# A change to a kernel

A Trainium2 kernel in Tile for eight cores. Each change is traced through the code before it is run; then its result is given, and at the end why.

## The inputs

From the reference program:

~~~python
kernel_name = 'mk_adj_ffn_d2_adj_r2_6b20e5'
~~~

The reference program's inputs, by name, type and shape, before any split over the cores:

~~~text
x: bfloat16 [16, 512, 256]
adj: bfloat16 [16, 512, 512]
L0_gnn_W1: bfloat16 [256, 256]
L0_gnn_b1: bfloat16 [256]
L0_gnn_W2: bfloat16 [256, 256]
L0_gnn_b2: bfloat16 [256]
L0_gnn_W3: bfloat16 [256, 256]
L0_gnn_b3: bfloat16 [256]
L0_ffn_Wr: bfloat16 [8, 256]
L0_ffn_br: bfloat16 [8]
L0_ffn_W1: bfloat16 [8, 256, 512]
L0_ffn_b1: bfloat16 [8, 512]
L0_ffn_W2: bfloat16 [8, 512, 256]
L0_ffn_b2: bfloat16 [8, 256]
L1_gnn_Wp: bfloat16 [8, 256, 32]
L1_gnn_bp: bfloat16 [8, 32]
L1_gnn_C: bfloat16 [8, 32, 32]
L1_ffn_gate_w: bfloat16 [64, 256]
L1_ffn_w1: bfloat16 [64, 256, 128]
L1_ffn_w3: bfloat16 [64, 256, 128]
L1_ffn_w2: bfloat16 [64, 128, 256]
L1_ffn_sw1: bfloat16 [256, 256]
L1_ffn_sw3: bfloat16 [256, 256]
L1_ffn_sw2: bfloat16 [256, 256]
~~~

## The kernel

This version passes the check below. Parts that the changes do not touch are left out, as marked.

~~~python
from collections import defaultdict
from contextlib import ExitStack
from itertools import chain
import concourse.bass as bass
import concourse.tile as tile
from concourse import mybir
from concourse.kernels.custom_comms.mesh import tile_mesh_allgather_device
F32 = mybir.dt.float32
BF16 = mybir.dt.bfloat16
I32 = mybir.dt.int32
ALU = mybir.AluOpType
ACT = mybir.ActivationFunctionType
AX = mybir.AxisListType
GROUPS = [list(range(8))]
MAGIC = 12582912.0
NBLK = 80
NSLOT = 64 * NBLK
UNITS = (4, 2)
DUMP = 100000.0
LAG = 6.0
def input_shard_spec():
    return {}
def kernel(tc, ins, outs):
# ... lines 24 to 26 left out
    with es:
        W = es.enter_context(tc.tile_pool(name="W", bufs=1))
        sb = es.enter_context(tc.tile_pool(name="sb", bufs=2))
        ps = es.enter_context(tc.tile_pool(name="ps", bufs=3, space=bass.MemoryType.PSUM))
        pS = es.enter_context(tc.tile_pool(name="pS", bufs=2, space=bass.MemoryType.PSUM))
        dr = es.enter_context(tc.tile_pool(name="dr", bufs=1, space=bass.MemoryType.DRAM))
        def psf(shape, name):
            return ps.tile(shape, F32, name=name, tag="g")
        def psb(shape, name):
            return ps.tile(shape, BF16, name=name, tag="g")
        xin, adjr = [], []
        for g in range(2):
            xi = W.tile([128, 4, 256], BF16, name=f"xin{g}")
            xin.append(xi)
        for g in range(2):
            ar = sb.tile([128, 8, 2, 256], BF16, name="every", bufs=2)
            adjr.append(ar[:, 0:4].rearrange("p a b c -> p a (b c)"))
        def load_x(g):
            nc.sync.dma_start(
                out=xin[g][:],
                in_=ins["x"][bass.ds(pid + 8 * g, 1), :, :].rearrange("o (t p) d -> p (o t) d", p=128),
            )
        def load_adj(g):
            nc.sync.dma_start(
                out=adjr[g],
                in_=ins["adj"][bass.ds(pid + 8 * g, 1), :, :].rearrange("o (t p) d -> p (o t) d", p=128),
            )
        load_x(0)
        load_adj(0)
        gW1 = W.tile([128, 2, 256], BF16, name="gW1")
        gW2 = W.tile([128, 2, 256], BF16, name="gW2")
        gW3 = W.tile([128, 2, 256], BF16, name="gW3")
        rows = W.tile([1, 520], BF16, name="rows")
        brow = W.tile([38, 128], BF16, name="brow")
        b2e = W.tile([8, 256], BF16, name="b2e")
        rin = W.tile([72, 256], BF16, name="rin")
        Wp = W.tile([128, 2, 256], BF16, name="Wp")
        Craw = W.tile([128, 2, 32], BF16, name="Craw")
        s13 = W.tile([128, 2, 2, 256], BF16, name="s13")
        s2 = W.tile([128, 2, 256], BF16, name="s2")
# ... lines 67 to 90 left out
        wcat = dr.tile([64, 3, 128, 256], BF16, name="wcat")
        pieces = [(4 * q, w) for q in range(16) for w in range(3)]
        def copy_weights(n):
            for _ in range(n):
                q, w = pieces.pop(0)
                src = ins["L1_ffn_" + ("w1", "w3", "w2")[w]][q : q + 4].rearrange("e a b -> e (a b)")
                last_c[:] = [nc.sync.dma_start(out=wcat[q : q + 4, w].rearrange("e p f -> e (p f)"), in_=src)]
        last_c = []
        copy_weights(13)
        identf = W.tile([128, 128], F32, name="identf")
# ... lines 101 to 105 left out
        ident = W.tile([128, 128], BF16, name="ident")
        nc.vector.tensor_copy(out=ident[:], in_=identf[:])
        ones = W.tile([128, 128], BF16, name="ones")
        nc.vector.memset(ones[:], 1.0)
        onesf = W.tile([128, 128], F32, name="onesf")
        nc.gpsimd.memset(onesf[:], 1.0)
        tri = W.tile([128, 128], BF16, name="tri")
# ... lines 113 to 116 left out
        hmask = W.tile([128, 4, 32], BF16, name="hmask")
# ... lines 118 to 125 left out
        iotp = W.tile([NBLK, 1], F32, name="iotp")
        nc.gpsimd.iota(iotp[:], pattern=[[0, 1]], base=0, channel_multiplier=1,
                       allow_small_or_imprecise_dtypes=True)
        rtri = W.tile([128, 8, 8], F32, name="rtri")
        nc.gpsimd.affine_select(
            out=rtri[:], in_=onesf[:, 0:64].rearrange("p (a b) -> p a b", a=8), compare_op=ALU.is_gt, fill=0.0,
            base=0, pattern=[[1, 8], [-1, 8]], channel_multiplier=0,
        )
        before = W.tile([128, 8], F32, name="before")
        nc.gpsimd.dma_start(out=before[:], in_=rtri[:, bass.ds(pid, 1), :].rearrange("p o r -> p (o r)"))
        iot8 = W.tile([128, 8], F32, name="iot8")
        nc.gpsimd.iota(iot8[:], pattern=[[1, 8]], base=0, channel_multiplier=0, allow_small_or_imprecise_dtypes=True)
        iotd = W.tile([128, 8], F32, name="iotd")
        nc.gpsimd.iota(iotd[:], pattern=[[128, 8]], base=0, channel_multiplier=1,
                       allow_small_or_imprecise_dtypes=True)
        nhalf = W.tile([128, 8], F32, name="nhalf")
        nc.gpsimd.memset(nhalf[:], -0.5)
        ebase = W.tile([128, 8], F32, name="ebase")
        nc.gpsimd.memset(ebase[:], 2.718281828459045)
        zero = W.tile([128, 512], BF16, name="zero")
        nc.vector.memset(zero[:], 0.0)
        scratch = [dr.tile([512 * UNITS[g] + 1024, 256], BF16, name=f"scr{g}") for g in range(2)]
        ybuf = [dr.tile([512 * UNITS[g], 256], BF16, name=f"yb{g}") for g in range(2)]
        scrf = dr.tile([NSLOT + 1024, 256], BF16, name="scrf")
        ybf = dr.tile([NSLOT, 256], BF16, name="ybf")
        def zero_fill(eng, buf, n):
            for i in range(0, n, 2560):
                m = min(2560, n - i)
                eng.dma_start(
                    out=buf[i : i + m, :].rearrange("(a p b) d -> p a (b d)", p=128, b=2),
                    in_=zero[:].unsqueeze(1).broadcast_to([128, m // 256, 512]),
                )
        pb = psb([128, 38], "pb")
        nc.tensor.transpose(pb[:], brow[:], ident[0:38, 0:38])
        bcol = W.tile([128, 38], F32, name="bcol")
        nc.vector.tensor_copy(out=bcol[:], in_=pb[:])
        b1col = W.tile([128, 8, 4], F32, name="b1col")
        nc.vector.tensor_copy(out=b1col[:], in_=pb[:, 4:36].rearrange("p (e k) -> p e k", e=8))
        pr = psb([128, 2, 72], "pr")
        for k in range(2):
            nc.tensor.transpose(pr[:, k, :], rin[:, k::2], ident[0:72, 0:72])
        rT = W.tile([128, 2, 72], BF16, name="rT")
        nc.vector.tensor_copy(out=rT[:], in_=pr[:])
        Cbd0 = W.tile([128, 2, 4, 32], BF16, name="Cbd0")
        for a in range(2):
            nc.vector.tensor_tensor(
                out=Cbd0[:, a], in0=hmask[:], in1=Craw[:, a, :].unsqueeze(1).broadcast_to([128, 4, 32]), op=ALU.mult
            )
        pc = psb([128, 2, 128], "pc")
        for a in range(2):
            nc.tensor.transpose(pc[:, a, :], Cbd0[:, a].rearrange("p a b -> p (a b)"), ident[:])
        Cbd = W.tile([128, 2, 128], BF16, name="Cbd")
        nc.vector.tensor_copy(out=Cbd[:], in_=pc[:])
        everyc = [W.tile([128, 8, 64], F32, name=f"everyc{g}") for g in range(2)]
        last_pow = []
        left = W.tile([128, 64], F32, name="left")
        def layernorm(x, g, pool=False):
            st = sb.tile([128, 4, 6], F32, name="lnst", tag="lnst")
            mv = sb.tile([128, 4, 2], F32, name="lnmv", tag="lnmv")
# ... lines 185 to 187 left out
            ve = sb.tile([128, 4], F32, name="lnve", tag="lnve")
            nc.vector.tensor_scalar(out=ve[:], in0=mv[:, :, 1], scalar1=1e-5, scalar2=None, op0=ALU.add)
            rs = sb.tile([128, 4], F32, name="lnrs", tag="lnrs")
            if pool:
                last_pow.append(nc.gpsimd.tensor_tensor(out=rs[:], in0=ve[:], in1=nhalf[:, 0:4], op=ALU.pow))
            else:
                nc.vector.tensor_scalar(
                    out=rs[:].bitcast(I32), in0=ve[:].bitcast(I32), scalar1=-0.5, scalar2=1597463007.0,
                    op0=ALU.mult, op1=ALU.add,
                )
                nc.vector.tensor_scalar(out=ve[:], in0=ve[:], scalar1=-0.5, scalar2=None, op0=ALU.mult)
                for _ in range(2):
                    sq = sb.tile([128, 4], F32, name="lnsq")
                    nc.vector.tensor_tensor(out=sq[:], in0=rs[:], in1=rs[:], op=ALU.mult)
                    nc.vector.tensor_tensor(out=sq[:], in0=sq[:], in1=ve[:], op=ALU.mult)
                    nc.vector.scalar_tensor_tensor(
                        out=rs[:], in0=sq[:], scalar=1.5, in1=rs[:], op0=ALU.add, op1=ALU.mult
                    )
            xn = sb.tile([128, 4, 256], BF16, name="xn", tag=f"xn{g}", bufs=1)
            for t in range(4):
                nc.vector.tensor_scalar(
                    out=xn[:, t], in0=x[:, t], scalar1=mv[:, t, 0:1], scalar2=rs[:, t : t + 1],
                    op0=ALU.subtract, op1=ALU.mult,
                )
            return xn
        def transp(xn, g, bufs=1):
            xT = sb.tile([128, 2, 512], BF16, name="xT", tag=f"xT{g}", bufs=bufs)
            pt = psb([128, 2, 512], "pt")
            for t in range(4):
                for k in range(2):
                    nc.tensor.transpose(pt[:, k, 128 * t : 128 * t + 128], xn[:, t, k::2], ident[:])
            nc.vector.tensor_copy(out=xT[:], in_=pt[:])
            return xT
        def graph(g):
            xT = transp(layernorm(xin[g], g, True), g)
            yield
            adjT = sb.tile([128, 4, 512], BF16, name="adjT", tag=f"adjT{g}", bufs=1)
            for h in range(2):
                pa = psb([128, 2, 512], "pa")
                for m in range(2):
                    for t in range(4):
                        mt = 2 * h + m
                        nc.tensor.transpose(
                            pa[:, m, 128 * t : 128 * t + 128], adjr[g][:, t, 128 * mt : 128 * mt + 128], ident[:]
                        )
                nc.scalar.copy(out=adjT[:, 2 * h : 2 * h + 2], in_=pa[:])
                yield
            x1 = sb.tile([128, 4, 256], F32, name="x1", tag=f"x1{g}", bufs=1)
            for li, (w, bi) in enumerate(((gW1, 0), (gW2, 2), (gW3, None))):
                sup = sb.tile([128, 4, 256], BF16, name="sup", tag=f"sup{g}", bufs=1)
# ... lines 238 to 247 left out
                if li < 2:
                    xT = sb.tile([128, 2, 512], BF16, name="xT", tag=f"xT{g}", bufs=1)
# ... lines 250 to 290 left out
            lg = sb.tile([128, 4, 8], F32, name="lg", tag=f"lg{g}", bufs=1)
            nc.vector.tensor_copy(out=lg[:], in_=pl[:])
            yield
            mx = sb.tile([128, 4, 8], F32, name="mx", tag=f"mx{g}", bufs=1)
            for t in range(4):
                nc.vector.max(out=mx[:, t], in_=lg[:, t])
            comb = sb.tile([128, 4, 8], F32, name="comb", tag=f"comb{g}", bufs=1)
            sel = sb.tile([128, 4, 8], BF16, name="sel")
# ... lines 299 to 306 left out
            act = sb.tile([128, 8], F32, name="act")
            nc.vector.tensor_reduce(out=act[:], in_=pn[:].rearrange("p t e -> p e t"), axis=AX.X, op=ALU.add)
            nc.vector.tensor_scalar(out=act[:], in0=act[:], scalar1=0.0, scalar2=None, op0=ALU.is_gt)
            cum = sb.tile([128, 8], F32, name="cum")
# ... lines 311 to 313 left out
            nact = sb.tile([1, 1], I32, name="nact", tag=f"nact{g}", bufs=1)
            nc.vector.tensor_copy(out=nact[:], in_=cum[0:1, 7:8])
            nc.vector.tensor_tensor(out=cum[:], in0=cum[:], in1=act[:], op=ALU.subtract)
            sel8 = sb.tile([128, 8, 8], F32, name="sel8", tag=f"sel8{g}", bufs=1)
# ... lines 318 to 324 left out
            eid = sb.tile([1, 8, 8], F32, name="eid")
# ... lines 326 to 328 left out
            eidf = sb.tile([1, 8], F32, name="eidf")
            nc.vector.tensor_reduce(out=eidf[:], in_=eid[:], axis=AX.X, op=ALU.add)
            eidi = sb.tile([1, 8], I32, name="eidi", tag=f"eidi{g}", bufs=1)
            nc.vector.tensor_copy(out=eidi[:], in_=eidf[:])
            yield
            df = sb.tile([128, 4, 8], F32, name="df")
# ... lines 335 to 337 left out
            th = sb.tile([128, 4, 8], F32, name="th")
            nc.scalar.activation(out=th[:], in_=df[:], func=ACT.Tanh, scale=0.5)
            dn = sb.tile([128, 4, 8], F32, name="dn")
            nc.vector.tensor_scalar(out=dn[:], in0=th[:], scalar1=1.0, scalar2=None, op0=ALU.add)
            nc.vector.reciprocal(out=dn[:], in_=dn[:])
            ex = sb.tile([128, 4, 8], F32, name="ex")
            nc.vector.tensor_scalar(out=ex[:], in0=dn[:], scalar1=2.0, scalar2=-1.0, op0=ALU.mult, op1=ALU.add)
            sm = sb.tile([128, 4], F32, name="sm")
# ... lines 346 to 352 left out
            combj = sb.tile([128, 8, 4], F32, name="combj", tag=f"combj{g}", bufs=1)
            prod = sb.tile([128, 8, 4, 8], F32, name="prod", bufs=1)
# ... lines 355 to 365 left out
            combT = sb.tile([8, 512], BF16, name="combT", tag=f"combT{g}", bufs=1)
# ... lines 367 to 378 left out
            def experts(js):
# ... lines 380 to 382 left out
                for j, er in zip(js, ers):
                    rare = js[0] > 0
                    ew = sb.tile([128, 2, 1024], BF16, name="ew", tag="ewr" if rare else "ew", bufs=1 if rare else 4)
                    eb = sb.tile([128, 4], F32, name="eb", tag="ebr" if rare else "eb", bufs=1 if rare else 4)
# ... lines 387 to 401 left out
                for j in js:
                    ew, eb = wl[j]
                    hT = [
                        sb.tile([128, 512], BF16, name="hT", tag="hTr" if rare else "hT", bufs=4 if rare else 6)
# ... lines 406 to 446 left out
            XpT = sb.tile([128, 2, 512], BF16, name="XpT", bufs=1)
            XcT = sb.tile([128, 2, 512], BF16, name="XcT", bufs=1)
            XpR = sb.tile([128, 4, 256], BF16, name="XpR", bufs=1)
            def project(a):
                pp = psf([128, 512], "ppT" + "ab"[g])
                for k in range(2):
# ... lines 453 to 463 left out
            for h in range(2):
                pp = psf([128, 2, 256], "ppR" + "ab"[g])
                for t in range(2):
                    n = 2 * h + t
                    for k in range(2):
                        nc.tensor.matmul(
                            pp[:, t], xT[:, k, 128 * n : 128 * n + 128], Wp[:, k], start=(k == 0), stop=False
                        )
                    nc.tensor.matmul(pp[:, t], ones[0:1, :], rows[:, 256:512], start=False, stop=True)
                nc.scalar.copy(out=XpR[:, 2 * h : 2 * h + 2], in_=pp[:])
                yield
            yield from project(1)
            x3 = x2
            for a in range(2):
                pav = ps.tile([128, 4, 128], F32, name="pav", bufs=1)
                nc.tensor.matmul(
                    pav[:].rearrange("p a b -> p (a b)"), zero[0:1, 0:128], zero[0:1, :], start=True, stop=False
                )
                for mt in range(4):
                    for hp in range(2):
                        pS_ = pS.tile([128, 2, 512], F32, name="pS")
                        for hh in range(2):
                            h4 = 2 * hp + hh
                            r = slice(32 * h4, 32 * h4 + 32)
                            nc.tensor.matmul(
                                pS_[:, hh], XpT[r, a, 128 * mt : 128 * mt + 128], XcT[r, a], start=True, stop=True,
                                tile_position=(32 * h4, 0),
                            )
                        sm_ = sb.tile([128, 2, 512], BF16, name="sm_")
                        nc.vector.tensor_tensor(
                            out=sm_[:], in0=pS_[:], in1=adjT[:, mt].unsqueeze(1).broadcast_to([128, 2, 512]),
                            op=ALU.mult,
                        )
                        at = sb.tile([128, 2, 512], BF16, name="at")
# ... lines 498 to 511 left out
            yield 'gnn'
            xn = layernorm(x3, g)
            xT = transp(xn, g)
            yield
            pl = psf([128, 4, 64], "pl2" + "ab"[g])
# ... lines 517 to 521 left out
            lg = sb.tile([128, 4, 64], F32, name="lg2", bufs=1)
            nc.vector.tensor_copy(out=lg[:], in_=pl[:])
            yield
            mx = sb.tile([128, 4, 8], F32, name="mx2", tag=f"mx2{g}", bufs=1)
            for t in range(4):
                nc.vector.max(out=mx[:, t], in_=lg[:, t])
            oh = sb.tile([128, 2, 4, 64], BF16, name="oh", tag=f"oh{g}", bufs=1)
            for k in range(2):
                nc.vector.tensor_tensor(
                    out=oh[:, k], in0=lg[:], in1=mx[:, :, k : k + 1].broadcast_to([128, 4, 64]), op=ALU.is_equal
                )
            ohs = sb.tile([128, 4, 64], BF16, name="ohs", tag=f"ohs{g}", bufs=1)
# ... lines 534 to 536 left out
            for t in range(4):
                nc.tensor.matmul(pp[:, t], tri[:], ohs[:, t], start=True, stop=(t == 0))
                for u in range(t):
                    nc.tensor.matmul(pp[:, t], ones[:], ohs[:, u], start=False, stop=(u == t - 1))
            for t in range(4):
                nc.tensor.matmul(pp[:, 4], ones[:], ohs[:, t], start=(t == 0), stop=(t == 3))
            pos = sb.tile([128, 5, 64], F32, name="pos", tag=f"pos{g}", bufs=1)
# ... lines 544 to 546 left out
            tile_mesh_allgather_device(
                tc, everyc[g][:], tot, "R p f -> S p R f", replica_groups=GROUPS, stream="counts"
            )
            yield "m1"
            gsum = sb.tile([128, 8, 64], F32, name="gsum", bufs=1)
            gs = nc.vector.tensor_tensor(
                out=gsum[:], in0=everyc[g][:], in1=before[:].unsqueeze(2).broadcast_to([128, 8, 64]), op=ALU.mult
            )
            behind("hr", gs)
            goff = sb.tile([128, 64], F32, name="goff", bufs=1)
            nc.vector.tensor_reduce(out=goff[:], in_=gsum[:].rearrange("p r e -> p e r"), axis=AX.X, op=ALU.add)
            nval = sb.tile([128, 64], F32, name="nval", tag=f"nval{g}", bufs=1)
            if g == 0:
                nc.vector.tensor_scalar(
                    out=nval[:], in0=goff[:], scalar1=-1.0, scalar2=512.0, op0=ALU.mult, op1=ALU.add
                )
            else:
                nc.vector.tensor_tensor(out=nval[:], in0=left[:], in1=goff[:], op=ALU.subtract)
            nc.vector.scalar_tensor_tensor(
                out=nval[:], in0=nval[:], scalar=0.0, in1=tot, op0=ALU.max, op1=ALU.min
            )
            nbk = sb.tile([128, 64], F32, name="nbk", tag=f"nbk{g}", bufs=1)
# ... lines 569 to 572 left out
            bend = sb.tile([128, 64], F32, name="bend", tag=f"bend{g}", bufs=1)
# ... lines 574 to 576 left out
            cmp = sb.tile([NBLK, 64], F32, name="cmp", bufs=1)
            nc.vector.tensor_scalar(out=cmp[:], in0=bend[0:NBLK, :], scalar1=iotp[:], scalar2=None, op0=ALU.is_le)
            ebk = sb.tile([NBLK, 1], F32, name="ebk")
# ... lines 580 to 584 left out
            ebi = sb.tile([1, NBLK], I32, name="ebi", tag=f"ebi{g}", bufs=1)
            nc.vector.tensor_scalar(out=ebi[:], in0=pe[:], scalar1=63.0, scalar2=None, op0=ALU.min)
            yield
            base = sb.tile([128, 64], F32, name="base")
            nc.vector.tensor_tensor(out=base[:], in0=bend[:], in1=nbk[:], op=ALU.subtract)
            nc.vector.tensor_scalar(out=base[:], in0=base[:], scalar1=64.0, scalar2=None, op0=ALU.mult)
            sl = sb.tile([128, 4, 64], F32, name="sl", bufs=1)
# ... lines 592 to 600 left out
            slk = sb.tile([128, 8], F32, name="slk", tag=f"slk{g}", bufs=1)
            tmp = sb.tile([128, 2, 4, 64], F32, name="tmp", bufs=1)
# ... lines 603 to 609 left out
            def scatter(buf, lim):
                far = sb.tile([128, 8], F32, name="far")
                nc.vector.tensor_scalar(out=far[:], in0=iotd[:], scalar1=float(lim), scalar2=None, op0=ALU.add)
                inn = sb.tile([128, 8], F32, name="inn")
                nc.vector.tensor_scalar(out=inn[:], in0=slk[:], scalar1=float(lim), scalar2=None, op0=ALU.is_lt)
                dst = sb.tile([128, 8], F32, name="dst")
                nc.vector.tensor_tensor(out=dst[:], in0=slk[:], in1=far[:], op=ALU.subtract)
                nc.vector.tensor_tensor(out=dst[:], in0=dst[:], in1=inn[:], op=ALU.mult)
                sli = sb.tile([128, 8], I32, name="sli", tag=f"sli{g}", bufs=1)
                nc.vector.tensor_tensor(out=sli[:], in0=dst[:], in1=far[:], op=ALU.add)
                prev_sc = []
                for k in range(2):
                    for t in range(4):
                        sc = nc.gpsimd.indirect_dma_start(
                            out=buf[:, :],
                            out_offset=bass.IndirectOffsetOnAxis(ap=sli[:, 4 * k + t : 4 * k + t + 1], axis=0),
                            in_=xn[:, t],
                            in_offset=None,
                        )
                        for p in prev_sc:
                            tc.declare_no_dep(sc.ins, p, reason="scatters write distinct slots")
                        prev_sc.append(sc.ins)
                slm = sb.tile([128, 8], I32, name="slm", tag=f"slm{g}", bufs=1)
                nc.vector.tensor_scalar(out=slm[:], in0=slk[:], scalar1=float(lim - 1), scalar2=None, op0=ALU.min)
                return slm
            lim = 512 * UNITS[g]
            slm = scatter(scratch[g], lim)
            if g == 0:
                nc.vector.tensor_reduce(
                    out=left[:], in_=everyc[0][:].rearrange("p r e -> p e r"), axis=AX.X, op=ALU.add
                )
                nc.vector.tensor_scalar(
# ... lines 642 to 644 left out
            def load_w(u):
                wov = sb.tile([128, 8, 768], BF16, name="wov", bufs=3)
                for q in range(2):
                    b = 8 * u + 4 * q
                    _, ers = nc.values_load_multi_w_load_instructions(
                        ebi[0:1, b : b + 4], engines=[mybir.EngineType.SP], min_val=0, max_val=63
                    )
                    for j in range(4):
                        last_w.append(
                            nc.sync.dma_start(
                                out=wov[:, 4 * q + j, :].rearrange("p (w f) -> p w f", w=3),
                                in_=wcat[bass.ds(ers[j], 1)].rearrange("o w p f -> p (o w) f"),
                            )
                        )
                return wov
            def load_x(u, src):
                xs = sb.tile([128, 4, 256], BF16, name="xs", bufs=3)
                nc.sync.dma_start(
                    out=xs[:], in_=src[512 * u : 512 * u + 512, :].rearrange("(b p) d -> p b d", p=128)
                )
                return xs
            def hidden(wov, sT):
                p13 = pS.tile([128, 2, 512], F32, name="pS")
                for j in range(8):
                    for w in range(2):
                        for k in range(2):
                            nc.tensor.matmul(
                                p13[:, w, 64 * j : 64 * j + 64],
                                wov[:, j, 256 * w + 128 * k : 256 * w + 128 * k + 128],
                                sT[:, k, 64 * j : 64 * j + 64],
                                start=(k == 0), stop=(k == 1),
                            )
                hr = sb.tile([128, 512], BF16, name="hr")
                marks["hr"].append(swiglu(p13[:, 0], p13[:, 1], hr[:]))
                return hr
            def outrows(u, wov, hr, dst):
                yr = sb.tile([128, 4, 256], BF16, name="yr", bufs=2)
                for h in range(2):
                    py = psf([128, 2, 256], "pyr" + "ab"[g])
                    for t in range(2):
                        for q in range(2):
                            j = 4 * h + 2 * t + q
                            yo = nc.tensor.matmul(
                                py[64 * q : 64 * q + 64, t], hr[:, 64 * j : 64 * j + 64], wov[:, j, 512:768],
                                start=True, stop=True, tile_position=(0, 64 * q),
                            )
                    nc.scalar.copy(out=yr[:, 2 * h : 2 * h + 2], in_=py[:])
                marks["yo"].append(yo)
                nc.sync.dma_start(
                    out=dst[512 * u : 512 * u + 512, :].rearrange("(b p) d -> p b d", p=128), in_=yr[:]
                )
            def load(m, n, src):
                both = [(load_w(u), load_x(u, src)) for u in range(min(m, n))]
                return [w for w, _ in both], [x for _, x in both]
            def units(n, src, dst, ahead):
                ws, xs = ahead
                m = len(ws)
                hr = [None] * n
                for u in range(n + 1):
                    if u < n:
                        sT = transp(xs[u], "s", 2)
                        yield
                        hr[u] = hidden(ws[u], sT)
                        yield
                    if u > 0:
                        outrows(u - 1, ws[u - 1], hr[u - 1], dst)
                        if u - 1 + m < n:
                            ws.append(load_w(u - 1 + m))
                            xs.append(load_x(u - 1 + m, src))
                        yield
            ahead = load(3, UNITS[g], scratch[g])
            yield "ml"
            if g == 0:
                rout = units(UNITS[g], scratch[g], ybuf[g], ahead)
                for _ in range(2):
                    next(rout)
                    yield
                yield "u0"
            hs = sb.tile([128, 2, 512], BF16, name="hs", bufs=1)
# ... lines 724 to 733 left out
            for h in range(2):
                py = psf([128, 2, 256], "pys" + "ab"[g])
                for t in range(2):
# ... lines 737 to 741 left out
                    nc.vector.scalar_tensor_tensor(
                        out=x3[:, n], in0=py[:, t], scalar=0.5, in1=x3[:, n], op0=ALU.mult, op1=ALU.add
                    )
                    yield
            ev = sb.tile([128, 4, 2], F32, name="ev", tag=f"ev{g}", bufs=1)
            nc.vector.tensor_scalar(out=ev[:], in0=mx[:, :, 0:2], scalar1=-1.0, scalar2=None, op0=ALU.mult)
            nc.gpsimd.tensor_tensor(
                out=ev[:].rearrange("p a b -> p (a b)"), in0=ebase[:], in1=ev[:].rearrange("p a b -> p (a b)"),
                op=ALU.pow,
            )
            nc.vector.tensor_scalar(out=ev[:], in0=ev[:], scalar1=1.0, scalar2=None, op0=ALU.add)
            nc.vector.reciprocal(out=ev[:], in_=ev[:])
            ssum = sb.tile([128, 4], F32, name="ssum", tag=f"ssum{g}", bufs=1)
            nc.vector.tensor_reduce(out=ssum[:], in_=ev[:], axis=AX.X, op=ALU.add)
            nc.vector.tensor_scalar(out=ssum[:], in0=ssum[:], scalar1=1e-20, scalar2=None, op0=ALU.add)
            nc.vector.reciprocal(out=ssum[:], in_=ssum[:])
            nc.vector.tensor_scalar(out=ssum[:], in0=ssum[:], scalar1=1.25, scalar2=None, op0=ALU.mult)
            wk = sb.tile([128, 2, 4], F32, name="wk", tag=f"wk{g}", bufs=1)
            nc.vector.tensor_scalar(
                out=wk[:].rearrange("p a b -> p (a b)"), in0=slk[:], scalar1=DUMP / 2, scalar2=None, op0=ALU.is_lt
            )
            nc.vector.tensor_tensor(
                out=wk[:], in0=wk[:], in1=ssum[:].unsqueeze(1).broadcast_to([128, 2, 4]), op=ALU.mult
            )
            nc.vector.tensor_tensor(
                out=wk[:], in0=wk[:], in1=ev[:].rearrange("p t k -> p k t"), op=ALU.mult
            )
            yield "m3"
            if g == 1:
                rout = units(UNITS[g], scratch[g], ybuf[g], ahead)
            yield from rout
            yield "m4"
            yield
            def combine(idx, src, pin=False):
                yg = sb.tile([128, 8, 256], BF16, name="yg", bufs=1)
                ot = sb.tile([128, 4, 256], BF16, name="ot", bufs=1)
                for t in range(4):
                    for k in range(2):
                        gi = nc.gpsimd.indirect_dma_start(
                            out=yg[:, 4 * k + t],
                            out_offset=None,
                            in_=src[:, :],
                            in_offset=bass.IndirectOffsetOnAxis(ap=idx[:, 4 * k + t : 4 * k + t + 1], axis=0),
                        )
                        if pin and t == 0 and k == 0:
                            tc.keep_in_program_order(gi)
                    cs = sb.tile([128, 256], F32, name="cs", bufs=1)
                    nc.vector.scalar_tensor_tensor(
                        out=cs[:], in0=yg[:, t], scalar=wk[:, 0, t : t + 1], in1=x3[:, t], op0=ALU.mult, op1=ALU.add
                    )
                    nc.vector.scalar_tensor_tensor(
                        out=ot[:, t], in0=yg[:, 4 + t], scalar=wk[:, 1, t : t + 1], in1=cs[:],
                        op0=ALU.mult, op1=ALU.add,
                    )
                es = [(g, h, sb.tile([128, 8, 2, 256], BF16, name="every", bufs=2)) for h in range(2)]
                flat = [every[:].rearrange("p r t d -> p r (t d)") for _, _, every in es]
                with tc.collective(replica_groups=GROUPS, shared_outs=flat, sems=2, stream="rows") as cc:
                    incs = [
                        cc.remote_dma_broadcast_einops(
                            flat[h], ot[:, 2 * h : 2 * h + 2].rearrange("p t d -> p (t d)"),
                            remote_sem=cc.sems[h], repeat="R p f -> S p R f",
                        )
                        for h in range(2)
                    ]
                    for h in range(2):
                        cc.wait_inc(cc.sems[h], incs[h], acquire=[flat[h]])
                return es
            def rest():
                zero_fill(nc.sync, scrf, NSLOT)
                idx = scatter(scrf, NSLOT)
                for _ in units(NBLK // 8, scrf, ybf, load(2, NBLK // 8, scrf)):
                    pass
                for e in combine(idx, ybf):
                    store(*e)
            res[g] = (combine(slm, ybuf[g], g == 1), rest)
            yield "m5"
        def store(g, h, every, pin=False):
            for t in range(2):
                last_w[:] = [nc.sync.dma_start(
                    out=outs[0][8 * g : 8 * g + 8, 256 * h + 128 * t : 256 * h + 128 * t + 128, :].rearrange(
                        "r p d -> p r d"
                    ),
                    in_=every[:, :, t],
                )]
                if pin:
                    tc.keep_in_program_order(last_w[-1])
        def swiglu(p1, p3, out):
            th = sb.tile([128, 512], F32, name="swt")
            nc.scalar.activation(out=th[:], in_=p1, func=ACT.Tanh, scale=0.5)
            nc.vector.scalar_tensor_tensor(
                out=th[:], in0=th[:], scalar=1.0, in1=p1, op0=ALU.add, op1=ALU.mult
            )
            return nc.vector.tensor_tensor(out=out, in0=th[:], in1=p3, op=ALU.mult)
# ... lines 835 to 837 left out
        def behind(mark, ins):
            if marks[mark]:
                tc.add_manual_dep(
                    ins.ins, marks[mark][-1].ins.name,
                    mybir.DependencyInfo(mybir.DependencyClass.NoSync, mybir.DependencyReason.DATA),
                    reason="after the units so far",
                )
        res = {}
        gens = [graph(0), graph(1)]
        def run(q, upto):
            for lab in gens[q]:
                if lab == upto:
                    return
                yield
        def merge(a, b, ca, cb, lag=0.0):
            now, live = [0.0, lag], [a, b]
            while live:
                k = min(range(len(live)), key=lambda v: now[v])
                if next(live[k], "end") == "end":
                    del live[k], now[k]
                else:
                    now[k] += (ca if live[k] is a else cb)
        def alone(a):
            for _ in a:
                pass
# ... lines 863 to 877 left out
        for _ in range(4):
# ... lines 879 to 885 left out
        nbs = sb.tile([1, 2, 8], F32, name="nbs", bufs=1)
        run = sb.tile([1, 64], F32, name="run", bufs=1)
        nc.gpsimd.memset(run[:], 512.0)
        for g in range(2):
            nb2 = sb.tile([1, 8, 64], F32, name="nb2", tag="gsum", bufs=1)
# ... lines 891 to 901 left out
        nbm = sb.tile([1, 1], F32, name="nbm", bufs=1)
        nc.vector.tensor_reduce(out=nbm[:], in_=nbs[:].rearrange("p g r -> p (g r)"), axis=AX.X, op=ALU.max)
        nbi = sb.tile([1, 1], I32, name="nbi", bufs=1)
# ... lines 905 to 914 left out
~~~

## The check

Each version is built for the chip and then run in the instruction-level simulator with its race detector on. The run must end, and the outputs must be finite and agree with the reference within bounds. A version can fail by a data race, a semaphore race, a deadlock, NaN or inf, wrong values, a read of memory that it has not written, or a refusal by the build. The simulator fills memory that was never written with NaN and refuses most reads of bytes that still belong to an earlier tile. Tile gives a tile its slot at its first write; tiles of one tag take their slots in the order in which the code first writes them, while other ready work may be reordered; a deadlock over slots is found when the kernel is built.

## Change 1, to the kernel above

~~~diff
--- before.py
+++ after.py
@@ -17,6 +17,7 @@
 NSLOT = 64 * NBLK
 UNITS = (4, 2)
 DUMP = 100000.0
+ROW = 260
 LAG = 6.0
 def input_shard_spec():
     return {}
@@ -142,18 +143,22 @@
         nc.gpsimd.memset(nhalf[:], -0.5)
         ebase = W.tile([128, 8], F32, name="ebase")
         nc.gpsimd.memset(ebase[:], 2.718281828459045)
-        zero = W.tile([128, 512], BF16, name="zero")
+        zero = W.tile([128, 2 * ROW], BF16, name="zero")
         nc.vector.memset(zero[:], 0.0)
-        scratch = [dr.tile([512 * UNITS[g] + 1024, 256], BF16, name=f"scr{g}") for g in range(2)]
-        ybuf = [dr.tile([512 * UNITS[g], 256], BF16, name=f"yb{g}") for g in range(2)]
-        scrf = dr.tile([NSLOT + 1024, 256], BF16, name="scrf")
-        ybf = dr.tile([NSLOT, 256], BF16, name="ybf")
+        scratch = [dr.tile([512 * UNITS[g] + 1024, ROW], BF16, name=f"scr{g}") for g in range(2)]
+        scrf = dr.tile([NSLOT + 1024, ROW], BF16, name="scrf")
+        iott = W.tile([128, 512], BF16, name="iott")
+        nc.gpsimd.iota(iott[:], pattern=[[1, 512]], base=-256, channel_multiplier=0,
+                       allow_small_or_imprecise_dtypes=True)
+        iotc = W.tile([128, 4], F32, name="iotc")
+        nc.gpsimd.iota(iotc[:], pattern=[[128, 4]], base=-256, channel_multiplier=1,
+                       allow_small_or_imprecise_dtypes=True)
         def zero_fill(eng, buf, n):
             for i in range(0, n, 2560):
                 m = min(2560, n - i)
                 eng.dma_start(
                     out=buf[i : i + m, :].rearrange("(a p b) d -> p a (b d)", p=128, b=2),
-                    in_=zero[:].unsqueeze(1).broadcast_to([128, m // 256, 512]),
+                    in_=zero[:].unsqueeze(1).broadcast_to([128, m // 256, 2 * ROW]),
                 )
         pb = psb([128, 38], "pb")
         nc.tensor.transpose(pb[:], brow[:], ident[0:38, 0:38])
@@ -203,10 +208,10 @@
                     nc.vector.scalar_tensor_tensor(
                         out=rs[:], in0=sq[:], scalar=1.5, in1=rs[:], op0=ALU.add, op1=ALU.mult
                     )
-            xn = sb.tile([128, 4, 256], BF16, name="xn", tag=f"xn{g}", bufs=1)
+            xn = sb.tile([128, 4, ROW], BF16, name="xn", tag=f"xn{g}", bufs=1)
             for t in range(4):
                 nc.vector.tensor_scalar(
-                    out=xn[:, t], in0=x[:, t], scalar1=mv[:, t, 0:1], scalar2=rs[:, t : t + 1],
+                    out=xn[:, t, 0:256], in0=x[:, t], scalar1=mv[:, t, 0:1], scalar2=rs[:, t : t + 1],
                     op0=ALU.subtract, op1=ALU.mult,
                 )
             return xn
@@ -215,7 +220,7 @@
             pt = psb([128, 2, 512], "pt")
             for t in range(4):
                 for k in range(2):
-                    nc.tensor.transpose(pt[:, k, 128 * t : 128 * t + 128], xn[:, t, k::2], ident[:])
+                    nc.tensor.transpose(pt[:, k, 128 * t : 128 * t + 128], xn[:, t, k:256:2], ident[:])
             nc.vector.tensor_copy(out=xT[:], in_=pt[:])
             return xT
         def graph(g):
@@ -477,7 +482,7 @@
             for a in range(2):
                 pav = ps.tile([128, 4, 128], F32, name="pav", bufs=1)
                 nc.tensor.matmul(
-                    pav[:].rearrange("p a b -> p (a b)"), zero[0:1, 0:128], zero[0:1, :], start=True, stop=False
+                    pav[:].rearrange("p a b -> p (a b)"), zero[0:1, 0:128], zero[0:1, 0:512], start=True, stop=False
                 )
                 for mt in range(4):
                     for hp in range(2):
@@ -525,6 +530,12 @@
             mx = sb.tile([128, 4, 8], F32, name="mx2", tag=f"mx2{g}", bufs=1)
             for t in range(4):
                 nc.vector.max(out=mx[:, t], in_=lg[:, t])
+            ev = sb.tile([128, 4, 2], F32, name="ev", tag=f"ev{g}", bufs=1)
+            nc.vector.tensor_scalar(out=ev[:], in0=mx[:, :, 0:2], scalar1=-1.0, scalar2=None, op0=ALU.mult)
+            nc.gpsimd.tensor_tensor(
+                out=ev[:].rearrange("p a b -> p (a b)"), in0=ebase[:], in1=ev[:].rearrange("p a b -> p (a b)"),
+                op=ALU.pow,
+            )
             oh = sb.tile([128, 2, 4, 64], BF16, name="oh", tag=f"oh{g}", bufs=1)
             for k in range(2):
                 nc.vector.tensor_tensor(
@@ -547,6 +558,20 @@
             tile_mesh_allgather_device(
                 tc, everyc[g][:], tot, "R p f -> S p R f", replica_groups=GROUPS, stream="counts"
             )
+            nc.vector.tensor_scalar(out=ev[:], in0=ev[:], scalar1=1.0, scalar2=None, op0=ALU.add)
+            nc.vector.reciprocal(out=ev[:], in_=ev[:])
+            ssum = sb.tile([128, 4], F32, name="ssum", tag=f"ssum{g}", bufs=1)
+            nc.vector.tensor_reduce(out=ssum[:], in_=ev[:], axis=AX.X, op=ALU.add)
+            nc.vector.tensor_scalar(out=ssum[:], in0=ssum[:], scalar1=1e-20, scalar2=None, op0=ALU.add)
+            nc.vector.reciprocal(out=ssum[:], in_=ssum[:])
+            xe = [xn, sb.tile([128, 4, ROW], BF16, name="xe", tag=f"xe{g}", bufs=1)]
+            nc.scalar.dma_start(out=xe[1][:, :, 0:256], in_=xn[:, :, 0:256])
+            for k in range(2):
+                meta = xe[k][:].bitcast(F32)
+                nc.vector.tensor_copy(out=meta[:, :, 128], in_=iotc[:])
+                nc.vector.scalar_tensor_tensor(
+                    out=meta[:, :, 129], in0=ssum[:], scalar=1.25, in1=ev[:, :, k], op0=ALU.mult, op1=ALU.mult
+                )
             yield "m1"
             gsum = sb.tile([128, 8, 64], F32, name="gsum", bufs=1)
             gs = nc.vector.tensor_tensor(
@@ -623,17 +648,14 @@
                         sc = nc.gpsimd.indirect_dma_start(
                             out=buf[:, :],
                             out_offset=bass.IndirectOffsetOnAxis(ap=sli[:, 4 * k + t : 4 * k + t + 1], axis=0),
-                            in_=xn[:, t],
+                            in_=xe[k][:, t],
                             in_offset=None,
                         )
                         for p in prev_sc:
                             tc.declare_no_dep(sc.ins, p, reason="scatters write distinct slots")
                         prev_sc.append(sc.ins)
-                slm = sb.tile([128, 8], I32, name="slm", tag=f"slm{g}", bufs=1)
-                nc.vector.tensor_scalar(out=slm[:], in0=slk[:], scalar1=float(lim - 1), scalar2=None, op0=ALU.min)
-                return slm
             lim = 512 * UNITS[g]
-            slm = scatter(scratch[g], lim)
+            scatter(scratch[g], lim)
             if g == 0:
                 nc.vector.tensor_reduce(
                     out=left[:], in_=everyc[0][:].rearrange("p r e -> p e r"), axis=AX.X, op=ALU.add
@@ -658,7 +680,7 @@
                         )
                 return wov
             def load_x(u, src):
-                xs = sb.tile([128, 4, 256], BF16, name="xs", bufs=3)
+                xs = sb.tile([128, 4, ROW], BF16, name="xs", bufs=3)
                 nc.sync.dma_start(
                     out=xs[:], in_=src[512 * u : 512 * u + 512, :].rearrange("(b p) d -> p b d", p=128)
                 )
@@ -677,7 +699,14 @@
                 hr = sb.tile([128, 512], BF16, name="hr")
                 marks["hr"].append(swiglu(p13[:, 0], p13[:, 1], hr[:]))
                 return hr
-            def outrows(u, wov, hr, dst):
+            def outrows(u, wov, xs, hr, acc):
+                meta = xs[:].bitcast(F32)
+                sel = sb.tile([128, 4, 512], BF16, name="selw", tag="ew", bufs=4)
+                for b in range(4):
+                    nc.vector.tensor_scalar(
+                        out=sel[:, b], in0=iott[:], scalar1=meta[:, b, 128:129], scalar2=meta[:, b, 129:130],
+                        op0=ALU.is_equal, op1=ALU.mult,
+                    )
                 yr = sb.tile([128, 4, 256], BF16, name="yr", bufs=2)
                 for h in range(2):
                     py = psf([128, 2, 256], "pyr" + "ab"[g])
@@ -690,16 +719,27 @@
                             )
                     nc.scalar.copy(out=yr[:, 2 * h : 2 * h + 2], in_=py[:])
                 marks["yo"].append(yo)
-                nc.sync.dma_start(
-                    out=dst[512 * u : 512 * u + 512, :].rearrange("(b p) d -> p b d", p=128), in_=yr[:]
-                )
+                if u % 2 == 0:
+                    for h in range(2):
+                        nc.tensor.matmul(
+                            acc[:, 2 * h : 2 * h + 2].rearrange("p a b -> p (a b)"), zero[0:1, 0:128],
+                            zero[0:1, 0:512], start=True, stop=False,
+                        )
+                for h in range(2):
+                    for b in range(4):
+                        for n in (2 * h, 2 * h + 1):
+                            nc.tensor.matmul(
+                                acc[:, n], sel[:, b, 128 * n : 128 * n + 128], yr[:, b],
+                                start=False, stop=(u % 2 == 1 and b == 3 and n % 2 == 1),
+                            )
             def load(m, n, src):
                 both = [(load_w(u), load_x(u, src)) for u in range(min(m, n))]
                 return [w for w, _ in both], [x for _, x in both]
-            def units(n, src, dst, ahead):
+            def units(n, src, ahead, out):
                 ws, xs = ahead
                 m = len(ws)
                 hr = [None] * n
+                part = x3
                 for u in range(n + 1):
                     if u < n:
                         sT = transp(xs[u], "s", 2)
@@ -707,15 +747,30 @@
                         hr[u] = hidden(ws[u], sT)
                         yield
                     if u > 0:
-                        outrows(u - 1, ws[u - 1], hr[u - 1], dst)
-                        if u - 1 + m < n:
-                            ws.append(load_w(u - 1 + m))
-                            xs.append(load_x(u - 1 + m, src))
+                        v = u - 1
+                        if v % 2 == 0:
+                            acc = pS.tile([128, 4, 256], F32, name="pS")
+                        outrows(v, ws[v], xs[v], hr[v], acc)
+                        if v % 2 == 1:
+                            if v == n - 1:
+                                to = out
+                            elif v == 1:
+                                to = sb.tile([128, 4, 256], F32, name="part", bufs=1)
+                            else:
+                                to = part
+                            for h in range(2):
+                                r = slice(2 * h, 2 * h + 2)
+                                nc.vector.tensor_tensor(out=to[:, r], in0=acc[:, r], in1=part[:, r], op=ALU.add)
+                            part = to
+                        if v + m < n:
+                            ws.append(load_w(v + m))
+                            xs.append(load_x(v + m, src))
                         yield
             ahead = load(3, UNITS[g], scratch[g])
             yield "ml"
+            ot = sb.tile([128, 4, 256], BF16, name="ot", bufs=2)
+            rout = units(UNITS[g], scratch[g], ahead, ot)
             if g == 0:
-                rout = units(UNITS[g], scratch[g], ybuf[g], ahead)
                 for _ in range(2):
                     next(rout)
                     yield
@@ -743,56 +798,10 @@
                         out=x3[:, n], in0=py[:, t], scalar=0.5, in1=x3[:, n], op0=ALU.mult, op1=ALU.add
                     )
                     yield
-            ev = sb.tile([128, 4, 2], F32, name="ev", tag=f"ev{g}", bufs=1)
-            nc.vector.tensor_scalar(out=ev[:], in0=mx[:, :, 0:2], scalar1=-1.0, scalar2=None, op0=ALU.mult)
-            nc.gpsimd.tensor_tensor(
-                out=ev[:].rearrange("p a b -> p (a b)"), in0=ebase[:], in1=ev[:].rearrange("p a b -> p (a b)"),
-                op=ALU.pow,
-            )
-            nc.vector.tensor_scalar(out=ev[:], in0=ev[:], scalar1=1.0, scalar2=None, op0=ALU.add)
-            nc.vector.reciprocal(out=ev[:], in_=ev[:])
-            ssum = sb.tile([128, 4], F32, name="ssum", tag=f"ssum{g}", bufs=1)
-            nc.vector.tensor_reduce(out=ssum[:], in_=ev[:], axis=AX.X, op=ALU.add)
-            nc.vector.tensor_scalar(out=ssum[:], in0=ssum[:], scalar1=1e-20, scalar2=None, op0=ALU.add)
-            nc.vector.reciprocal(out=ssum[:], in_=ssum[:])
-            nc.vector.tensor_scalar(out=ssum[:], in0=ssum[:], scalar1=1.25, scalar2=None, op0=ALU.mult)
-            wk = sb.tile([128, 2, 4], F32, name="wk", tag=f"wk{g}", bufs=1)
-            nc.vector.tensor_scalar(
-                out=wk[:].rearrange("p a b -> p (a b)"), in0=slk[:], scalar1=DUMP / 2, scalar2=None, op0=ALU.is_lt
-            )
-            nc.vector.tensor_tensor(
-                out=wk[:], in0=wk[:], in1=ssum[:].unsqueeze(1).broadcast_to([128, 2, 4]), op=ALU.mult
-            )
-            nc.vector.tensor_tensor(
-                out=wk[:], in0=wk[:], in1=ev[:].rearrange("p t k -> p k t"), op=ALU.mult
-            )
             yield "m3"
-            if g == 1:
-                rout = units(UNITS[g], scratch[g], ybuf[g], ahead)
             yield from rout
             yield "m4"
-            yield
-            def combine(idx, src, pin=False):
-                yg = sb.tile([128, 8, 256], BF16, name="yg", bufs=1)
-                ot = sb.tile([128, 4, 256], BF16, name="ot", bufs=1)
-                for t in range(4):
-                    for k in range(2):
-                        gi = nc.gpsimd.indirect_dma_start(
-                            out=yg[:, 4 * k + t],
-                            out_offset=None,
-                            in_=src[:, :],
-                            in_offset=bass.IndirectOffsetOnAxis(ap=idx[:, 4 * k + t : 4 * k + t + 1], axis=0),
-                        )
-                        if pin and t == 0 and k == 0:
-                            tc.keep_in_program_order(gi)
-                    cs = sb.tile([128, 256], F32, name="cs", bufs=1)
-                    nc.vector.scalar_tensor_tensor(
-                        out=cs[:], in0=yg[:, t], scalar=wk[:, 0, t : t + 1], in1=x3[:, t], op0=ALU.mult, op1=ALU.add
-                    )
-                    nc.vector.scalar_tensor_tensor(
-                        out=ot[:, t], in0=yg[:, 4 + t], scalar=wk[:, 1, t : t + 1], in1=cs[:],
-                        op0=ALU.mult, op1=ALU.add,
-                    )
+            def combine(ot):
                 es = [(g, h, sb.tile([128, 8, 2, 256], BF16, name="every", bufs=2)) for h in range(2)]
                 flat = [every[:].rearrange("p r t d -> p r (t d)") for _, _, every in es]
                 with tc.collective(replica_groups=GROUPS, shared_outs=flat, sems=2, stream="rows") as cc:
@@ -808,12 +817,13 @@
                 return es
             def rest():
                 zero_fill(nc.sync, scrf, NSLOT)
-                idx = scatter(scrf, NSLOT)
-                for _ in units(NBLK // 8, scrf, ybf, load(2, NBLK // 8, scrf)):
+                scatter(scrf, NSLOT)
+                of = sb.tile([128, 4, 256], BF16, name="ot", bufs=2)
+                for _ in units(NBLK // 8, scrf, load(2, NBLK // 8, scrf), of):
                     pass
-                for e in combine(idx, ybf):
+                for e in combine(of):
                     store(*e)
-            res[g] = (combine(slm, ybuf[g], g == 1), rest)
+            res[g] = (combine(ot), rest)
             yield "m5"
         def store(g, h, every, pin=False):
             for t in range(2):
~~~

### Trace

1. The diff, in order.
   - `ROW = 260` is new. `zero` becomes [128,520]; `scratch` and `scrf` get 260-wide rows; `ybuf` and `ybf` go. `iott` [128,512] BF16 and `iotc` [128,4] F32 are new, and `zero_fill` writes 520 per row pair.
   - `xn` is [128,4,260]; `transp` reads `k:256:2`; the `pav` opener reads `zero[0:1, 0:512]`.
   - `ev` and its Pool `pow` move before the count gather; `ssum`, `xe` and meta columns come after it.
   - `scatter` sends `xe[k][:, t]` and returns nothing; `xs` is 260 wide.
   - `outrows` builds `selw` (tag "ew") and adds into `acc` (tag "pS"); `units` folds `acc` into `part` or `out`.
   - `ot` has two slots; gathers, `wk`, `cs`, `yg`, a yield and the pin go.

2. Are zero-filled rows complete? For n=2048, `m // 256` is 8, and `(a p b)` with b=2 gives [128,8,520]. The source is `zero` broadcast to [128,8,520]. The shapes agree, provided the unseen call for `scratch` covers 512*UNITS rows as the reads need. An empty slot then carries index 0.0 and weight 0.0, so its `sel` row is 0 everywhere.

3. Who writes columns 256 to 259 before the scatter? `meta = xe[k][:].bitcast(F32)` is [128,4,130]; columns 128 and 129 cover exactly bf16 256 to 259. Both are written for k=0 and k=1. Columns 0 to 255 of `xe[1]` come from the scalar-queue DMA, which reads `xn` after layernorm. Tile orders these against the scatter by overlap. The first layernorm of each graph leaves the four tail columns unwritten, but `transp` stops at 256. Row bytes are 520, so the F32 view is 4-byte aligned.

4. Do moved weights have their inputs? `ev` reads `mx` just after the `max` loop; `ebase` is set at the start. Then 1/(1+e^-mx), the sum over two, its reciprocal, and `(ssum*1.25)*ev[:, :, k]`, all [128,4]. This equals the old `wk` without the DUMP mask. Is the mask missed? A far token goes to `lim + iotd`, rows lim to lim+1023, while units read only rows below lim. Such a token contributes nothing, as a token past `DUMP / 2` did with the mask.

5. Do the indices match in bf16? `iotc[p,t]` is 128t+p-256, from -256 to 255; `iott` holds the same integers. All have magnitude at most 256, exact with eight significant bits. For token 300 (t=2, p=44), meta is 44.0 and column 300 of `iott` is 44; that is n=2, row 44 of the output, the position of `x3[44,2]`. Correct.

6. Do slot rows agree between `xs`, `sel` and `yr`? `xs[p,b]` is slot 128b+p. For j=5: h=1, t=0, q=1, so rows 64 to 127 of `yr[:,2]`, which are slots 320 to 383, equal to 64j onward. In `acc[:, n]` the contraction is over p for each b, so the sum is weighted by the right slot.

7. Is the accumulation sound? `acc` is 4 KiB, two banks. On even u the zero matmul with start=True covers 512 columns and all 128 partitions of each bank; the rest use start=False. By the Trainium skill on PSUM, the first clears the bank's bits and a later one adds where the bit is set, so clearing once per bank is right. For u=1 the last matmul in bank h is b=3, n=2h+1, which carries stop. Other groups open in between sit in other tiles. The vector add has only one PSUM input.

8. Are the partial sums right? n=4: v=1 writes `part`=acc+x3, v=3 writes `out`=acc+part. n=2: v=1 equals n-1, so `out`=acc+x3. n=10: v=3,5,7 update `part` in place, v=9 writes `out`. Is x3 final by then? For g=0 only two steps of `rout` run before the shared expert, covering u=0's transpose and hidden; the first add comes after "m3".

9. Can "pS" stall with two slots? Alone: hidden(0), hidden(1), acc0, hidden(2), close of acc0, hidden(3), acc2, close. When hidden(2) asks, acc0 holds one slot and the older p13 is freed by its swiglu. No cycle. With the other graph's attention, `pS_` tiles pass through the remaining slot and need nothing from acc. Two open accs would hold both slots, and a p13 written before their close would wait for one of them to close: g1's own run has no hidden between its open and close, so that needs g0's units merged beside it. The merge calls are left out; no printed line shows that overlap.

10. Do the longer holds on `xs` stall? `xs` now lives until `outrows`, where `wov` also ends. Both have three slots and are loaded in pairs, so `xs` has the same order and lifetime as `wov`; load 3 follows `outrows(0)`. Closed.

11. Does `selw` in tag "ew" harm the expert weights? Both are 4096 B in a four-slot tag. A selw frees after its PE reads, which need yr and acc, and not a later ew. The body of `experts` is partly left out.

12. What about removed waits? The yr store, ybuf gathers and the pin go together with their buffers. `ot` now feeds the broadcast directly, and its readers wait on the vector add. `ot` slot reuse by `of` waits for the broadcast.

13. Space: +4160 for two xe, about 160 for xn and xs, +1024 `iott`, +4096 `part`, +2048 `ot`; less 4096 `yg`, 1024 `cs`. About 6 KiB net; the total cannot be formed.

14. Can the bf16 view of an F32 weight matter? Its low half may be a bf16 NaN pattern. Only DMAs move it as bf16, without a cast; vector reads use the F32 view, and matmul operands stop at 256. The values used are finite. A bf16 `sel` rounds weights by about 0.2 to 0.4 percent, similar to the rounding of `yr`.

15. Weighing: no fault follows from the printed lines. The riskiest new access is `acc`, held across two units in a two-slot tag; the close at odd v before the next acc keeps one slot moving. Remaining risks are the unseen merge order, space, and a finite check on DMA bytes. The forecast is a pass.

Verdict before the run: it passes the check (chance of passing: 70 in 100).

### Result

The version produced NaN or inf.

~~~text
concourse.bass_interp.WorkerFailure: Worker process crashed during simulation: 1 (exit code 1), 2 (exit code 1), 3 (exit code 1), 4 (exit code 1), 5 (exit code 1), 6 (exit code 1), 7 (exit code 1), 8 (exit code 1)
Worker 1 raised bass_rust.NonfiniteError: xn_2058 has 1 nan elements, 0.0030048076923076925%
(The other workers' errors are in this exception's `raised`, and on stderr.)
~~~

## Trying a fix

Step 14 names the fault. One element at 0.0030048 percent gives 33280, which is 128*260: one scatter source `xn[:, t]`, with the low half of a weight at column 258. Storing the weight as bf16 in column 259 above a zero half keeps every moved element finite.

~~~diff
--- before.py
+++ after.py
@@ -570,6 +570,7 @@
                 meta = xe[k][:].bitcast(F32)
                 nc.vector.tensor_copy(out=meta[:, :, 128], in_=iotc[:])
+                nc.vector.memset(meta[:, :, 129], 0.0)
                 nc.vector.scalar_tensor_tensor(
-                    out=meta[:, :, 129], in0=ssum[:], scalar=1.25, in1=ev[:, :, k], op0=ALU.mult, op1=ALU.mult
+                    out=xe[k][:, :, 259], in0=ssum[:], scalar=1.25, in1=ev[:, :, k], op0=ALU.mult, op1=ALU.mult
                 )
             yield "m1"
~~~

The F32 view of column 129 becomes the bf16 weight exactly, and the indices already have zero low halves. `sel` is bf16, so its values do not change. The memset and the bf16 write overlap on one engine and Tile orders them; no space is added. The risk lies in what the NaN hid: the `acc` groups, the unseen zero-fill calls and the merge order. A pass is likely. Chance of passing: 80 in 100.

The patched version passed the check.

The run confirms that removing the low half cures the NaN; nothing it hid, `acc` included, then failed. The patched version was not run on a chip. The patch gives up the weight's low 16 bits, which the BF16 `sel` would have rounded away in any case. It serves `scratch` and `scrf` alike, since both scatters read the same `xe`; no second place needs mending. The order between the memset and the weight's write is needed.

## Why change 1 failed

The rule comes from the message: a scatter's source typed BF16 may not read as nonfinite, even where the DMA only moves it. Before the change the scattered rows held nothing but normalized BF16 values, and the weights stayed in the F32 tile `wk`.

Only the simulator's check objects to these bytes. The scatter's source and destination are both BF16, the Trainium skill ("DMA: Bandwidth & Descriptors") describes a cast as a source dtype that differs from the destination's, and the reader restores F32 by bitcast. From this it is inferred that a chip would carry the original weights unchanged, so the patch quiets the check and mends no fault that a chip would meet.

The trace in hindsight. Step 14 went wrong at the decisive place. It wrote "Its low half may be a bf16 NaN pattern", then closed the point with "Only DMAs move it as bf16, without a cast". It took for granted that a moved operand is not checked, though the check as stated lists "NaN or inf" as a failure apart from the demand on the outputs. Step 15 kept "a finite check on DMA bytes" as a remaining risk but ranked `acc` above it; the patched version passed with `acc` unchanged.

The printed code allowed a count. A low half reads as NaN with all eight exponent bits set and a nonzero fraction: 254 of 65536 patterns, about 0.4%. Each graph has eight scatters with 128 weights in each, on eight cores, for two graphs: 16384 weights and about 63 expected hits if the low halves are spread evenly over their patterns. On that assumption, avoiding every NaN pattern is practically impossible.

Step 3 checked coverage and alignment of the tail columns, but not what the F32 bytes mean under the tile's own type. Steps 5 and 7, on the indices and on the accumulation, hold.

To carry over. When a change packs F32 values by bitcast into a BF16 tile that a DMA then moves as BF16, treat each half-word as a value the simulator's finite check reads, and count how often a low half forms a NaN or inf pattern.
